# A change to a kernel

A Trainium2 kernel in raw Bass. Each change is traced through the code before it is run; then its result is given, and at the end why.

## The inputs

From the reference program:

~~~python
kernel_name = 'mk_perceiver_d2_seqx_r4_3cf217'
~~~

The reference program's inputs, by name, type and shape:

~~~text
x: float32 [128, 32, 256]
ctx_1024: float32 [128, 257, 256]
mask_BxSxS2_ik1: int32 [128, 32, 257]
L0_xattn_Wq: float32 [256, 256]
L0_xattn_bq: float32 [256]
L0_xattn_Wk: float32 [256, 256]
L0_xattn_bk: float32 [256]
L0_xattn_Wv: float32 [256, 256]
L0_xattn_bv: float32 [256]
L0_xattn_Wo: float32 [256, 256]
L0_xattn_bo: float32 [256]
L0_attn_W_in: float32 [512, 256]
L0_attn_conv_w: float32 [256, 3]
L0_attn_W_x: float32 [96, 256]
L0_attn_W_dt: float32 [256, 64]
L0_attn_b_dt: float32 [256]
L0_attn_A_log: float32 [256, 16]
L0_attn_D_param: float32 [256]
L0_attn_W_C: float32 [256, 16]
L0_attn_W_out: float32 [256, 256]
L0_ffn_w1: float32 [1024, 256]
L0_ffn_b1: float32 [1024]
L0_ffn_w2: float32 [256, 1024]
L0_ffn_b2: float32 [256]
L1_xattn_Wq: float32 [256, 256]
L1_xattn_Wk: float32 [256, 256]
L1_xattn_Wv: float32 [256, 256]
L1_xattn_Wo: float32 [256, 256]
L1_attn_w_qkv: float32 [256, 768]
L1_attn_w_proj: float32 [256, 256]
L1_attn_b_proj: float32 [256]
L1_ffn_switch_w: float32 [256, 8]
L1_ffn_switch_b: float32 [8]
L1_ffn_w1: float32 [8, 256, 1024]
L1_ffn_b1: float32 [8, 1024]
L1_ffn_w2: float32 [8, 1024, 256]
L1_ffn_b2: float32 [8, 256]
~~~

## The kernel

This version passes the check below. Parts that the changes do not touch are left out, as marked.

~~~python
from contextlib import ExitStack
import numpy as np
import concourse.bass as bass
from concourse import mybir
F32 = mybir.dt.float32
F16 = mybir.dt.float16
F8 = mybir.dt.float8e4
BF16 = mybir.dt.bfloat16
I32 = mybir.dt.int32
U32 = mybir.dt.uint32
ALU = mybir.AluOpType
ACT = mybir.ActivationFunctionType
AX = mybir.AxisListType
P = 128
D = 256
NB, T, S2 = 128, 32, 257
TOK = NB * T
NT = TOK // P
H, DH = 16, 16
GB = P // T
C = D // P
EPS = 1e-5
WS = 64.0
PS = 4096.0
BIG = 1.0e30
def wait(eng, sem, value):
    if isinstance(value, int) and value <= 0:
        return
    eng.wait_ge(sem, value)
def split_products(hi_lo_a, hi_lo_b):
    (ah, al), (bh, bl) = hi_lo_a, hi_lo_b
    return [(ah, bh), (ah, bl), (al, bh)]
class Space:
    def __init__(self, nc, ctx, name):
        self.nc, self.ctx, self.name, self.numbers = nc, ctx, name, []
# ... lines 36 to 51 left out
    def sb(self, name, shape, dt):
        return self.ctx.enter_context(self.nc.sbuf_tensor(f"{self.name}_{name}", shape, dt))
    def ps(self, name, shape, dt=F32):
        return self.ctx.enter_context(self.nc.psum_tensor(f"{self.name}_{name}", shape, dt))
    def sem(self, name):
        sem = self.ctx.enter_context(self.nc.semaphore(f"{self.name}_{name}"))
        self.numbers.append(sem.num)
        return sem
# ... lines 60 to 67 left out
        sp = Space(nc, ctx, name)
# ... lines 69 to 72 left out
        block = ctx.enter_context(nc.Block())
        @block.sync
        def _(sync):
            for n, (w, h, _, _) in enumerate(pairs):
                sync.dma_start(stage[n][:], w.rearrange("(c p) o -> p c o", p=h.shape[0])).then_inc(landed[n], 16)
# ... lines 78 to 85 left out
        def _(pool):
            for n, (_, h, lo, _) in enumerate(pairs):
                pool.wait_ge(hi_done, n + 1)
                pool.tensor_tensor(lo[:], stage[n][:], h[:], ALU.subtract).then_inc(lo_done, 1)
            pool.wait_ge(lo_done, len(pairs))
        @block.vector
        def _(dve):
            statistics(dve, xres, norm)
# ... lines 94 to 117 left out
        for _ in range(3):
# ... lines 119 to 124 left out
        self.xres, self.norm, self.done = xres, norm, sp.sem("xn_done")
    def __call__(self, dve, g, out):
        at = bass.ds(g, 1)
        dve.tensor_scalar(out, self.xres[:, bass.ds(g * D, D)], self.norm["mean"][:, at], self.norm["rstd"][:, at],
                          ALU.subtract, ALU.mult).then_inc(self.done, 1)
def cross_attention(nc, d, xres, con, norm, layer):
    soft = layer == 0
    with ExitStack() as ctx:
        sp = Space(nc, ctx, f"x{layer}")
        sb, ps, sem = sp.sb, sp.ps, sp.sem
        pre = f"L{layer}_xattn_"
        W = {k: (sb(f"w{k}h", [P, C, D], F16), sb(f"w{k}l", [P, C, D], F16)) for k in "qkvo"}
# ... lines 137 to 139 left out
        ctx32 = [sb(f"ctx32_{n}", [P, GB, C, S2], F32) for n in range(2)]
        ctxp = [(sb(f"ctxh{n}", [P, GB, C, 256], F16), sb(f"ctxl{n}", [P, GB, C, 256], F16)) for n in range(2)]
        mraw = sb("mraw", [P, GB, S2], I32)
        masked = [sb(f"masked{n}", [P, GB, S2], F32) for n in range(2)]
        xn = sb("xn", [P, D], F32)
        xnp = (sb("xnh", [P, C, P], F16), sb("xnl", [P, C, P], F16))
        qp = (sb("qh", [P, C, P], F16), sb("ql", [P, C, P], F16))
        qbd = [(sb(f"qbdh{n}", [P, GB, C, 8, T], F16), sb(f"qbdl{n}", [P, GB, C, 8, T], F16)) for n in range(2)]
        K = [(sb(f"kh{n}", [P, C, 256], F16), sb(f"kl{n}", [P, C, 256], F16)) for n in range(2)]
        V = [(sb(f"vh{n}", [P, C, 256], F16), sb(f"vl{n}", [P, C, 256], F16)) for n in range(4)]
        kx = [(sb(f"kxh{n}", [P, C, GB], F16), sb(f"kxl{n}", [P, C, GB], F16)) for n in range(2)]
        xk = (sb("xkh", [P, C, 96], F16), sb("xkl", [P, C, 96], F16))
        vx3 = sb("vx3", [96, D], F16)
        vxm = [sb(f"vxm{n}", [96, GB, D], F16) for n in range(2)]
# ... lines 154 to 160 left out
        pT = [(sb(f"pTh{n}", [P, 2, 512], F16), sb(f"pTl{n}", [P, 2, 512], F16)) for n in range(1 if soft else 2)]
        px = [sb(f"px{n}", [P, 96], F32) for n in range(2)]
        px3 = sb("px3", [96, P], F16)
        oT = [sb(f"oT{n}", [P, GB, C, T], F32) for n in range(2)]
        ob = sb("ob", [P, C, P], F32)
        obp = (sb("obh", [P, C, P], F16), sb("obl", [P, C, P], F16))
        psK, psV, psO, psM = ps("psK", [P, 512]), ps("psV", [P, 512]), ps("psO", [P, 512]), ps("psM", [P, 512])
        psS, psT = ps("psS", [P, 1024]), ps("psT", [P, 1024])
        psA = psM[:, 0:256]
        psX = psM[0:96, 256:384]
# ... lines 171 to 173 left out
        SC = 0.25 / (WS * WS)
        PXS = 1.0 if soft else PS
        const_in, bias_ready, px_zeroed = sem("const_in"), sem("bias_ready"), sem("px_zeroed")
        ctx_in = [sem(f"ctx_in{n}") for n in range(2)]
        mask_in, mask_used = sem("mask_in"), sem("mask_used")
        pool_passed, sync_passed = sem("pool_passed"), sem("sync_passed")
        ctx_hi, ctx_split, xk_hi, xk_ready = sem("ctx_hi"), sem("ctx_split"), sem("xk_hi"), sem("xk_ready")
        norm_tile = LayerNorm(sp, xres, norm)
        xnT_mm, xn_hi, xn_lo = sem("xnT_mm"), sem("xn_hi"), sem("xn_lo")
        q_mm, q_hi, q_lo, qbd_ready = sem("q_mm"), sem("q_hi"), sem("q_lo"), sem("qbd_ready")
        vx_mm, vx_hi, vx_lo, vxm_ready = sem("vx_mm"), sem("vx_hi"), sem("vx_lo"), sem("vxm_ready")
        k_mm, k_hi, k_lo = sem("k_mm"), sem("k_hi"), sem("k_lo")
        v_mm, v_hi, v_lo = sem("v_mm"), sem("v_hi"), sem("v_lo")
        s_mm, sx_taken, s_max, nm_ready, dve_passed = (sem(k) for k in ("s_mm", "sx_taken", "s_max", "nm_ready", "dve_passed"))
        exp_done, r_ready, p_norm = sem("exp_done"), sem("r_ready"), sem("p_norm")
        p_main = sem("p_main")
        t_mm, pt_hi, pt_lo, pv_mm = sem("t_mm"), sem("pt_hi"), sem("pt_lo"), sem("pv_mm")
        pxT_mm, px_hi, px_lo, o_full = sem("pxT_mm"), sem("px_hi"), sem("px_lo"), sem("o_full")
        o_part, o_ext, ob_ready, ob_hi, ob_lo = sem("o_part"), sem("o_ext"), sem("ob_ready"), sem("ob_hi"), sem("ob_lo")
        wo_mm, bo_added, x_done = sem("wo_mm"), sem("bo_added"), sem("x_done")
        block = ctx.enter_context(nc.Block())
        def mm_split(eng, out, lhs, rhs, start, stop, lint=False):
# ... lines 196 to 202 left out
        LASTI = NT // 2 - 1
        def run(eng, body):
            body(0)
            with eng.Fori(1, LASTI) as i:
                body(i)
            body(LASTI)
# ... lines 209 to 230 left out
            def body(i):
                for gp in range(2):
                    load(i, gp)
# ... lines 234 to 446 left out
            def output(i, gp):
                g = i * 2 + gp
                pe.wait_ge(ob_lo, g + 1)
                mm_split(pe, psA, [both(obp, lambda o: o[:, c, :]) for c in range(C)],
                         [both(W["o"], lambda w: w[:, c, :]) for c in range(C)], True, True).then_inc(wo_mm, 1)
# ... lines 452 to 485 left out
            def attend(i, c):
                if started(i, c, 2):
                    pv(i, c)
                    if c % 2 == 1:
                        pv257(i, c)
# ... lines 491 to 522 left out
            def hi_xn(i, gp):
                g = i * 2 + gp
                act.wait_ge(xnT_mm, g + 1)
                wait(act, q_mm, g)
                act.activation(xnp[0][:].rearrange("p c t -> p (c t)"), psA, ACT.Copy).then_inc(xn_hi, 1)
# ... lines 528 to 561 left out
            def hi_v(i, c):
                b = i * 8 + c
                act.wait_ge(v_mm, b + 1)
                wait(act, pv_mm, b - 3)
                act.activation(V[c % 4][0][:].rearrange("p a b -> p (a b)"), psV[:], ACT.Copy).then_inc(v_hi, 1)
# ... lines 567 to 636 left out
        def _(dve):
# ... lines 638 to 645 left out
            def ln(i, gp):
                g = i * 2 + gp
                wait(dve, xnT_mm, g)
                norm_tile(dve, g, xn[:])
            def lo_xn(i, gp):
                g = i * 2 + gp
                dve.wait_ge(xn_hi, g + 1)
                dve.tensor_tensor(xnp[1][:].rearrange("p c t -> p (c t)"), psA,
                                  xnp[0][:].rearrange("p c t -> p (c t)"), ALU.subtract).then_inc(xn_lo, 1)
            def lo_q(i, gp):
# ... lines 656 to 698 left out
            def lo_pT(i, c):
# ... lines 700 to 714 left out
            def lo_px(i, c):
                q = i * 4 + (c - 3) // 2
                dve.wait_ge(px_hi, q + 1)
                dve.scalar_tensor_tensor(px3[64:96, :], psX[64:96, :], PXS, px3[64:96, :], ALU.mult, ALU.subtract)\
                    .then_inc(px_lo, 1)
            def lo_k(i, c):
# ... lines 721 to 727 left out
            def lo_v(i, c):
# ... lines 729 to 733 left out
            def extract(i, c):
                q = i * 4 + (c - 3) // 2
                gp, jp = ((c - 2) // 4) % 2, ((c - 2) % GB) // 2
                dve.wait_ge(o_part, q * 3 + 1)
                dst = oT[gp][:, 2 * jp:2 * jp + 2].rearrange("p j c t -> p (j c) t")
                src = psO[:].rearrange("p (n h t) -> p n h t", h=4, t=T)
                for h in range(1, 4):
                    if h > 1:
                        dve.wait_ge(o_part, q * 3 + h)
                    last = dve.scalar_tensor_tensor(dst, src[:, :, h, :], con["mask4"][:, h:h + 1], dst,
                                                    ALU.mult, ALU.add)
                    last.then_inc(o_part if h < 3 else o_ext, 1)
            def lo_ob(i, gp):
                g = i * 2 + gp
                dve.wait_ge(ob_ready, g + 1)
                dve.wait_ge(ob_hi, g + 1)
                dve.tensor_tensor(obp[1][:], ob[:], obp[0][:], ALU.subtract).then_inc(ob_lo, 1)
            def residual(i, gp):
                g = i * 2 + gp
                dve.wait_ge(wo_mm, g + 1)
                if soft:
                    dve.wait_ge(bo_added, g + 1)
                row = xres[:, bass.ds(g * D, D)]
                dve.scalar_tensor_tensor(row, psA, 1.0 / (WS * WS), row, ALU.mult, ALU.add).then_inc(x_done, 1)
# ... lines 758 to 765 left out
            def body(i):
                for c in range(8):
# ... lines 768 to 791 left out
                    if started(i, c, 2 - (not soft)):
                        lo_pT(i, c)
                    lo_v(i, c)
            run(dve, body)
            if soft:
                softmax_max(LASTI, 8)
                recip(LASTI, 8)
            else:
                lo_pT(LASTI, 8)
            extract(LASTI, 7)
            if soft:
                lo_pT(LASTI, 8)
            lo_px(LASTI, 9)
            if soft:
                lo_pT(LASTI, 9)
# ... lines 807 to 812 stand in the diff
    with ExitStack() as ctx:
        sp = Space(nc, ctx, "f0")
        sb, ps, sem = sp.sb, sp.ps, sp.sem
        W1 = (sb("w1h", [P, C, 1024], F16), sb("w1l", [P, C, 1024], F16))
        begin_layer(nc, "f0w", xres, norm, [(d["L0_ffn_w1"], *W1, WS)])
        w2, w2q = sb("w2", [P, HC, D], F32), sb("w2q", [P, HC, D], F8)
        b1 = sb("b1", [P, HC], F32)
        b2, b2q = sb("b2", [P, D], F32), sb("b2q", [P, D], F16)
        xn = sb("xn", [P, D], F32)
        xnp = [(sb(f"xnh{n}", [P, C, SPAN * P], F16), sb(f"xnl{n}", [P, C, SPAN * P], F16)) for n in range(2)]
        hid = [sb(f"hid{n}", [P, HC, SPAN * P], F8) for n in range(2)]
        y16 = [sb(f"y16_{n}", [P, D], F16) for n in range(2)]
        psX = ps("psX", [P, 512])
        psH = [ps(f"psH{n}", [P, 512]) for n in range(4)]
        psY = [ps(f"psY{n}", [P, 512]) for n in range(2)]
        const_in, wq_ready = sem("const_in"), sem("wq_ready")
        norm_tile = LayerNorm(sp, xres, norm)
        xnT_mm, xn_hi, xn_lo = sem("xnT_mm"), sem("xn_hi"), sem("xn_lo")
        act_passed, pe_passed = sem("act_passed"), sem("pe_passed")
        h_mm, h_done, y_mm, y_done, x_done = sem("h_mm"), sem("h_done"), sem("y_mm"), sem("y_done"), sem("x_done")
        block = ctx.enter_context(nc.Block())
        LASTI = NI - 1
        def run(eng, body):
            body(0)
            with eng.Fori(1, LASTI) as i:
                body(i)
            body(LASTI)
        def ahead(i, c):
# ... lines 841 to 844 left out
        def _(sync):
            sync.dma_start(w2[:], d["L0_ffn_w2"].rearrange("(k p) o -> p k o", p=P)).then_inc(const_in, 16)
            sync.dma_start(b1[:], d["L0_ffn_b1"]).then_inc(const_in, 16)
            sync.dma_start(b2[:], d["L0_ffn_b2"].rearrange("(a n) -> a n", a=1).to_broadcast([P, D])).then_inc(const_in, 16)
        @block.tensor
        def _(pe):
            def xnT(i, c):
                n = i * 8 + c
                pe.wait_ge(norm_tile.done, n + 1)
                wait(pe, xn_lo, n)
                for k in range(C):
                    last = pe.transpose(psX[:, k * P:(k + 1) * P], xn[:, k * P:(k + 1) * P], con["ident"][:])
                last.then_inc(xnT_mm, 1)
            def hidden(i, c, k):
                gp = c // SPAN
                pe.wait_ge(xn_lo, i * 8 + (gp + 1) * SPAN)
                done = i * 16 + (gp * HC + k)
                wait(pe, h_done, done - 3)
                prods = [p for cc in range(C) for p in split_products(
# ... lines 864 to 892 left out
        def _(act):
            act.wait_ge(const_in, 48)
            def hi_xn(i, c):
# ... lines 896 to 900 left out
            def relu(i, c, k):
                gp = c // SPAN
                done = i * 16 + (gp * HC + k)
# ... lines 904 to 918 left out
        def _(dve):
# ... lines 920 to 922 left out
            def lo_xn(i, c):
                n, gp, t = i * 8 + c, (c // SPAN) % 2, c % SPAN
                dve.wait_ge(xn_hi, n + 1)
                dve.tensor_tensor(xnp[gp][1][:, :, t * P:(t + 1) * P], psX[:, 0:D].rearrange("p (c t) -> p c t", c=C),
                                  xnp[gp][0][:, :, t * P:(t + 1) * P], ALU.subtract).then_inc(xn_lo, 1)
            def ln(i, c):
                n = i * 8 + c
                wait(dve, xnT_mm, n)
                norm_tile(dve, n, xn[:])
            def residual(i, c):
# ... lines 933 to 937 left out
                row = xres[:, bass.ds(n * D, D)]
# ... lines 939 to 955 left out
def state_space(nc, d, xres, con, norm):
    NS, R, NQ = 16, 64, 4
    HS = NS // 2
    ST = 2 * P
    NST, U = TOK // ST, 4
    YS = 1.0 / 32
    with ExitStack() as ctx:
        sp = Space(nc, ctx, "m0")
        sb, ps, sem = sp.sb, sp.ps, sp.sem
        pre = "L0_attn_"
# ... lines 966 to 973 left out
        xn = sb("xn", [P, 2, D], F32)
        xnp = (sb("xnh", [P, C, ST], F16), sb("xnl", [P, C, ST], F16))
# ... lines 976 to 987 left out
        S = [sb(f"s{q}", [P, HS, ST], F32) for q in range(NQ)]
# ... lines 989 to 992 left out
        psX, psC, psZO, psPB = ps("psX", [P, 512]), ps("psC", [P, 512]), ps("psZO", [P, 512]), ps("psPB", [P, 512])
        psDt, psCm = ps("psDt", [P, 512]), ps("psCm", [P, 512])
        psS = [ps(f"psS{n}", [P, 512]) for n in range(2)]
        const_in, rate_exp, rate_ready, zeroed = sem("const_in"), sem("rate_exp"), sem("rate_ready"), sem("zeroed")
        norm_tile = LayerNorm(sp, xres, norm)
        xnT_mm, xn_hi, xn_lo, xc_mm, z_mm, zs_done = (sem(k) for k in ("xnT_mm", "xn_hi", "xn_lo", "xc_mm", "z_mm", "zs_done"))
# ... lines 999 to 1003 left out
        sync_passed = sem("sync_passed")
        a_done, bx_done, scan_done, s_mm = sem("a_done"), sem("bx_done"), sem("scan_done"), sem("s_mm")
        y_prod, y_done, y_hi, y_lo = sem("y_prod"), sem("y_done"), sem("y_hi"), sem("y_lo")
        o_mm, o_done, x_done = sem("o_mm"), sem("o_done"), sem("x_done")
        block = ctx.enter_context(nc.Block())
        LASTI = NST // U - 1
        def run(eng, body):
            body(0)
            with eng.Fori(1, LASTI) as i:
                body(i)
            body(LASTI)
        def exists(i, c, off):
            return not isinstance(i, int) or 0 <= U * i + c + off < NST
        def flat(t):
            return t[:].rearrange("p c t -> p (c t)")
# ... lines 1019 to 1032 left out
            def body(i):
                for c in range(U):
                    spread_b(i, c)
# ... lines 1036 to 1065 left out
            def part(pair, f):
                return (f(pair[0]), f(pair[1]))
# ... lines 1068 to 1359 left out
def self_attention(nc, d, xres, con, norm):
    ST, NST = 2 * P, NT // 2
    U, V4 = 4, H // 4
    SC = 0.25 / (WS * WS)
    with ExitStack() as ctx:
        sp = Space(nc, ctx, "a1")
        sb, ps, sem = sp.sb, sp.ps, sp.sem
# ... lines 1367 to 1370 left out
        def parts(name, shape, turns):
            return [(sb(f"{name}h{n}", shape, F16), sb(f"{name}l{n}", shape, F16)) for n in range(turns)]
        xn = sb("xn", [P, 2, D], F32)
        (xnp,) = parts("xn", [P, C, ST], 1)
        qp, K = parts("q", [P, C, ST], 2), parts("k", [P, C, ST], 2)
        vp = parts("vp", [P, 2 * D], 2)
        V = parts("v", [P, GB, 2 * D], U)
        qbd = parts("qbd", [P, C, 2 * GB, 4, T], 2)
        prob = [sb(f"prob{n}", [P, V4 * GB, T], F32) for n in range(2)]
        mx, sm, rs = ([sb(f"{k}{n}", [P, V4 * GB], F32) for n in range(2)] for k in ("mx", "sm", "rs"))
        (pT,) = parts("pT", [P, V4, 4 * T], 1)
        o = sb("o", [P, C * GB, T], F32)
        (obp,) = parts("ob", [P, C, P], 1)
        psXV, psQK, psT, psY = (ps(k, [P, 512]) for k in ("psXV", "psQK", "psT", "psY"))
        psS, psO = ps("psS", [P, 2, 512]), ps("psO", [P, 1024])
# ... lines 1386 to 1397 left out
        def run(eng, body):
            body(0)
            with eng.Fori(1, LASTI) as i:
                body(i)
            body(LASTI)
        def exists(i, c, off, per=2):
            return not isinstance(i, int) or 0 <= per * U * i + c + off < per * NST
        def flat(t):
            return t.rearrange("p a b -> p (a b)")
# ... lines 1407 to 1409 left out
        def _(sync):
            sync.dma_start(b_proj[:], d["L1_attn_b_proj"].rearrange("(a n) -> a n", a=1).to_broadcast([P, D]))\
                .then_inc(const_in, 16)
# ... lines 1413 to 1466 left out
            def part(pair, f):
                return (f(pair[0]), f(pair[1]))
# ... lines 1469 to 1486 left out
            def queries(i, c):
                qk(i, c, 0, psQK, k_lo, 0, q_mm)
            def keys(i, c):
                qk(i, c, D, psQK, q_lo, 1, k_mm)
# ... lines 1491 to 1647 left out
            def lo_xn(i, c):
                lo(i, c, xn_hi, xnp, psXV, xn_lo)
            def lo_q(i, c):
                lo(i, c, q_hi, qp[c % 2], psQK, q_lo)
            def lo_k(i, c):
                lo(i, c, k_hi, K[c % 2], psQK, k_lo)
            def lo_v(i, c):
                n = i * U + c
                dve.wait_ge(v_hi, n + 1)
                dve.tensor_tensor(vp[c % 2][1][:], psXV[:], vp[c % 2][0][:], ALU.subtract).then_inc(v_lo, 1)
# ... lines 1658 to 1725 left out
def experts(nc, d, xres, con, norm, out):
    E, F = 8, 1024
    FC = F // P
    SLOTS = (TOK + E * (P - 1)) // P
    PIECE = C * F
    ROW = D + 4
# ... lines 1732 to 1741 left out
def sort_tokens(nc, d, xres, con, norm, W, b1, b2, owner, rows_dram):
    E, SLOTS, PIECE = 8, owner.shape[1], 2048
    ID, ROW = D + 1, D + 4
# ... lines 1745 to 1780 left out
        def run(eng, body, first=0):
            body(first)
            with eng.Fori(first + 1, first + LASTI) as i:
                body(i)
            body(first + LASTI)
# ... lines 1786 to 1871 left out
            def ln(i, c):
                t = i * U + c
                wait(dve, xnT_mm, t - 1)
                norm_tile(dve, t, xn[c % 2])
# ... lines 1876 to 1957 left out
            def body(i):
                for c in range(U):
                    put(i, c)
# ... lines 1961 to 1963 left out
def expert_tiles(nc, con, W, b1, b2, owner, rows_dram, out):
    SLOTS, PIECE, FC, U = owner.shape[1], 2048, 8, 8
    PROB, ID, MEAN, RSTD, ROW = D, D + 1, D + 2, D + 3, D + 4
    with ExitStack() as ctx:
# ... lines 1968 to 1988 left out
        def run(eng, body):
            body(0)
            with eng.Fori(1, LASTI) as i:
                body(i)
            body(LASTI)
        def exists(i, c, off):
            return not isinstance(i, int) or 0 <= i * U + c + off < SLOTS
        def at(i, c, off):
            return i + (c + off) // U, (c + off) % U
# ... lines 1998 to 2000 left out
        def _(sync):
            def load(i, c):
                s = i * U + c
                wait_apart(sync, put[c], i * 16, passed)
                sync.dma_start(row[c][:], rows_dram[bass.ds(s * P, P)]).then_inc(row_in[c], 16)
            def body(i):
                for c in range(U):
                    if exists(i, c, 0):
                        load(i, c)
            run(sync, body)
        @block.tensor
        def _(pe):
# ... lines 2013 to 2033 left out
            def outputs(i, c, e):
# ... lines 2035 to 2037 left out
                prods = [p for k in range(FC) for p in split_products(
# ... lines 2039 to 2056 left out
        def _(act):
            def hi_xn(i, c):
# ... lines 2059 to 2117 left out
        def _(dve):
            def normalise(i, c):
# ... lines 2120 to 2122 left out
                dve.tensor_scalar(xn[c % 2][:], row[c][:, 0:D], row[c][:, MEAN:MEAN + 1], row[c][:, RSTD:RSTD + 1],
                                  ALU.subtract, ALU.mult).then_inc(xn_done, 1)
            def lo_xn(i, c):
                s = i * U + c
                dve.wait_ge(xn_hi, s + 1)
                dve.tensor_tensor(xnp[c % 2][1][:].rearrange("p c t -> p (c t)"), psX[:, 0:D],
                                  xnp[c % 2][0][:].rearrange("p c t -> p (c t)"), ALU.subtract).then_inc(xn_lo, 1)
            def lo_hid(i, c, half):
                s = i * U + c
                dve.wait_ge(hid_hi, s * 2 + (half + 1))
# ... lines 2133 to 2135 left out
            def finish(i, c):
# ... lines 2137 to 2140 left out
                dve.scalar_tensor_tensor(yb[:], psY[c % 2][:, 0:D], 1.0 / WS, b2[:, bass.ds(e * D, D)],
                                         ALU.mult, ALU.add).then_inc(y_taken, 1)
# ... lines 2143 to 2162 left out
def program(nc, d, out, phases):
    with ExitStack() as ctx:
        sp = Space(nc, ctx, "all")
        xres = sp.sb("xres", [P, NT * D], F32)
        con = {"ident": sp.sb("ident", [P, P], F32), "mask8": sp.sb("mask8", [P, 8], F16),
# ... lines 2168 to 2170 left out
        con_in, x_in, x_out = sp.sem("con_in"), sp.sem("x_in"), sp.sem("x_out")
        with nc.Block() as block:
            @block.sync
            def _(sync):
                sync.dma_start(xres[:].rearrange("p (g f) -> p g f", f=D),
                               d["x"].rearrange("(g p) f -> p g f", p=P)).then_inc(x_in, 16)
                for name, tile in con.items():
                    sync.dma_start(tile[:], d["con_" + name]).then_inc(con_in, 16)
                sync.wait_ge(x_in, 16)
                sync.wait_ge(con_in, 16 * len(con))
        for phase in phases:
            LAYERS[phase](nc, d, xres, con, norm, out)
        if phases[-1] == "e1":
            return
        with nc.Block() as block:
            @block.sync
            def _(sync):
                sync.dma_start(out[0:TOK].rearrange("(g p) f -> p g f", p=P),
                               xres[:].rearrange("p (g f) -> p g f", f=D)).then_inc(x_out, 16)
                sync.wait_ge(x_out, 16)
LAYERS = {
# ... lines 2192 to 2198 stand in the diff
ORDER = ("x0", "m0", "f0", "x1", "a1", "e1")
def constants():
    p = np.arange(P)
    mask8 = (p[:, None] // DH == np.arange(8)[None, :]).astype(np.float16)
    mask4 = ((p[:, None] % 64) // DH == np.arange(4)[None, :]).astype(np.float32)
# ... lines 2204 to 2209 stand in the diff
    router = {"rt_tri": (p[:, None] < p[None, :]).astype(np.float32), "rt_ones": np.ones((P, P), np.float32),
# ... lines 2211 to 2223 stand in the diff
              "L1_xattn_Wq", "L1_xattn_Wk", "L1_xattn_Wv", "L1_xattn_Wo"):
        a[k] = a[k].T
    for k in ("L0_xattn_bq", "L0_xattn_bk", "L0_xattn_bv"):
        a[k] = a[k].reshape(-1, P).T
    for k in ("L0_attn_b_dt", "L0_attn_D_param"):
        a[k] = a[k].reshape(-1, P).T
    for k in ("L0_attn_conv_w", "L0_attn_A_log"):
        a[k] = a[k].reshape(C, P, -1).transpose(1, 0, 2)
    wdt, wc = a.pop("L0_attn_W_dt"), a.pop("L0_attn_W_C")
    a["L0_attn_W_dtC"] = np.concatenate([wdt, np.zeros_like(wc), wc])
    a["L0_ffn_b1"] = a["L0_ffn_b1"].reshape(-1, P).T
    w1, w2 = a.pop("L1_ffn_w1"), a.pop("L1_ffn_w2")
    E = w1.shape[0]
    w1, w2 = w1.reshape(E, C, P, -1), w2.reshape(E, -1, P, D)
    a["L1_ffn_w"] = np.stack([w.transpose(0, 2, 1, 3).reshape(E, P, -1) for w in (w1, w2)], 1).reshape(2 * E, P, -1)
# ... lines 2239 to 2252 left out
~~~

## The check

Each version is built for the chip and then run in the instruction-level simulator with its race detector on. The run must end, and the outputs must be finite and agree with the reference within bounds. A version can fail by a data race, a semaphore race, a deadlock, NaN or inf, wrong values, a read of memory that it has not written, or a refusal by the build. The simulator fills memory that was never written with NaN and refuses most reads of bytes that still belong to an earlier tile. The race detector takes semaphore waits and drains, with what follows from them, as order. Queue order serves between TensorE's matmuls and transposes, except in the row-tile case below; on another engine it does not order a compute instruction's write after an earlier compute instruction's read, whatever the distance. It also counts as data races, when nothing orders them, two engines on one PSUM bank and 32-partition quadrant, reads included; two matmuls from different row tiles of one tiling mode into one bank and quadrant; and two Pool instructions in which different Q7 cores both read or both write the same 16 partitions, the cores being counted from each operand's start partition. A wait on an engine's compute instruction covers its earlier compute instructions. Most reads of SBUF or PSUM bytes last written under another tensor's name are refused, padding included.

## Change 1, to the kernel above

~~~diff
--- before.py
+++ after.py
@@ -807,6 +807,465 @@
             extract(LASTI, 9)
             lo_ob(LASTI, 1)
             residual(LASTI, 1)
+def sigmoid_attention(nc, d, xres, con, norm):
+    RG, LAST = 2, S2 - 1
+    SC = 0.25 / (WS * WS)
+    with ExitStack() as ctx:
+        sp = Space(nc, ctx, "x1")
+        sb, ps, sem = sp.sb, sp.ps, sp.sem
+        pre = "L1_xattn_"
+        W = {k: (sb(f"w{k}h", [P, C, D], F16), sb(f"w{k}l", [P, C, D], F16)) for k in "qkvo"}
+        begin_layer(nc, "x1w", xres, norm, [(d[pre + "W" + k], *W[k], WS) for k in "qkvo"])
+        def parts(name, shape, turns):
+            return [(sb(f"{name}h{n}", shape, F16), sb(f"{name}l{n}", shape, F16)) for n in range(turns)]
+        ctx32 = [sb(f"ctx32_{n}", [P, GB, C, LAST], F32) for n in range(2)]
+        ctxp = parts("ctx", [P, GB, C, LAST], 2)
+        last32 = sb("last32", [P, C, NB], F32)
+        (lastp,) = parts("last", [P, C, NB], 1)
+        kx = sb("kx", [P, C, NB], F32)
+        (vxp,) = parts("vx", [P, D], 1)
+        vxr = [sb(f"vxr{n}", [64, GB, D], F16) for n in range(2)]
+        vxm = [sb(f"vxm{n}", [64, GB, D], F16) for n in range(2)]
+        own_head, head_sum = sb("own_head", [64, D], F16), sb("head_sum", [P, C, 64], F32)
+        xn = sb("xn", [P, D], F32)
+        (xnp,), (qp,) = parts("xn", [P, C, P], 1), parts("q", [P, C, P], 1)
+        qx = sb("qx", [P, C, P], F32)
+        qbd = parts("qbd", [P, C, GB, 4, T], 2)
+        K, V = parts("k", [P, C, LAST], 4), parts("v", [P, 2, D], 4)
+        pT = parts("pT", [P, RG, 2, C * P], 4)
+        px32 = sb("px32", [64, P], F32)
+        px3 = [sb(f"px3_{n}", [64, P], F16) for n in range(2)]
+        oT = [sb(f"oT{n}", [P, C, GB, T], F32) for n in range(2)]
+        (obp,) = parts("ob", [P, C, P], 1)
+        vx_dram = nc.dram_tensor("x1_vx", (2, NB, D), F16, kind="Internal").ap()
+        psK, psV, psO, psM = ps("psK", [P, 512]), ps("psV", [P, 512]), ps("psO", [P, 512]), ps("psM", [P, 512])
+        psS = [ps(f"psS{n}", [P, RG * 512]) for n in range(2)]
+        psA, psX = psM[:, 0:256], psM[0:64, 256:384]
+        const_in, ctx_in = sem("const_in"), [sem(f"ctx_in{n}") for n in range(2)]
+        vx_out, vxr_in = sem("vx_out"), [sem(f"vxr_in{n}") for n in range(2)]
+        pool_passed, sync_passed = sem("pool_passed"), sem("sync_passed")
+        last_hi, last_lo, kx_mm, kx_done, vx_mm, vx_hi, vx_lo = (sem(k) for k in (
+            "last_hi", "last_lo", "kx_mm", "kx_done", "vx_mm", "vx_hi", "vx_lo"))
+        ctx_hi, ctx_split, vxm_ready = sem("ctx_hi"), sem("ctx_split"), sem("vxm_ready")
+        norm_tile = LayerNorm(sp, xres, norm)
+        xnT_mm, xn_hi, xn_lo = sem("xnT_mm"), sem("xn_hi"), sem("xn_lo")
+        q_mm, q_hi, q_lo, qx_done, qbd_ready = (sem(k) for k in ("q_mm", "q_hi", "q_lo", "qx_done", "qbd_ready"))
+        px_mm, px_sig, px_hi, px_lo = (sem(k) for k in ("px_mm", "px_sig", "px_hi", "px_lo"))
+        k_mm, k_hi, k_lo, v_mm, v_hi, v_lo = (sem(k) for k in ("k_mm", "k_hi", "k_lo", "v_mm", "v_hi", "v_lo"))
+        s_mm, sig_done, pt_hi, pt_lo, pv_mm = (sem(k) for k in ("s_mm", "sig_done", "pt_hi", "pt_lo", "pv_mm"))
+        o_part, o_ext, ob_hi, ob_lo, wo_mm, x_done = (sem(k) for k in (
+            "o_part", "o_ext", "ob_hi", "ob_lo", "wo_mm", "x_done"))
+        block = ctx.enter_context(nc.Block())
+        LASTI = NT // 2 - 1
+        def run(eng, body):
+            body(0)
+            with eng.Fori(1, LASTI) as i:
+                body(i)
+            body(LASTI)
+        def exists(i, c, off):
+            return not isinstance(i, int) or 0 <= i * 8 + c + off < NB
+        def at(i, c, off):
+            return i + (c + off) // 8, (c + off) % 8
+        def flat(t):
+            return t[:].rearrange("p a b -> p (a b)")
+        def heads(t):
+            return t[:].rearrange("p (n h t) -> p n h t", h=4, t=T)
+        def own_cols(h):
+            return psO[:].rearrange("p (c j h t) -> p c j h t", c=C, h=4, t=T)[:, :, :, h, :]
+        def pair_of(t, jp):
+            return t[:, :, 2 * jp:2 * jp + 2, :]
+        @block.sync
+        def _(sync):
+            sync.dma_start(last32[:], d["ctxLast"]).then_inc(const_in, 16)
+            sync.dma_start(own_head[:], d["x1_own_head"]).then_inc(const_in, 16)
+            sync.dma_start(head_sum[:], d["x1_head_sum"]).then_inc(const_in, 16)
+            def load(i, gp):
+                g = i * 2 + gp
+                wait_apart(sync, ctx_split, (g - 1) * GB, sync_passed)
+                sync.dma_start(ctx32[gp][:], d["ctxT"][bass.ds(g, 1)].rearrange("a p j c s -> (a p) j c s")[:, :, :, 0:LAST])\
+                    .then_inc(ctx_in[gp], 16)
+            def load_vx(i, gp):
+                g = i * 2 + gp
+                wait_apart(sync, vxm_ready, g - 1, sync_passed)
+                for r in range(4):
+                    src = vx_dram[r % 2:r % 2 + 1, bass.ds(g * GB, GB), :].to_broadcast([16, GB, D])
+                    sync.dma_start(vxr[gp][16 * r:16 * r + 16], src).then_inc(vxr_in[gp], 16)
+            load(0, 0)
+            load(0, 1)
+            sync.wait_ge(vx_lo, 1)
+            for k in range(2):
+                sync.dma_start(vx_dram[k], vxp[k][:]).then_inc(vx_out, 16)
+            sync.wait_ge(vx_out, 32)
+            def body(i):
+                for gp in range(2):
+                    if not (isinstance(i, int) and i == 0):
+                        load(i, gp)
+                    load_vx(i, gp)
+            run(sync, body)
+        @block.gpsimd
+        def _(pool):
+            def split(i, gp, j):
+                g = i * 2 + gp
+                hi, lo = ctxp[gp]
+                b = g * GB + j
+                wait_apart(pool, ctx_in[gp], i * 16 + 16, pool_passed)
+                wait_apart(pool, v_mm, b - 7, pool_passed)
+                src = ctx32[gp][:, j]
+                pool.tensor_scalar(hi[:, j], src, 1.0, 1.0, ALU.mult, ALU.mult).then_inc(ctx_hi, 1)
+                pool.wait_ge(ctx_hi, b + 1)
+                pool.tensor_tensor(lo[:, j], src, hi[:, j], ALU.subtract).then_inc(ctx_split, 1)
+            def spread(i, gp):
+                g = i * 2 + gp
+                pool.wait_ge(q_lo, g + 1)
+                wait(pool, s_mm, (g - 1) * GB)
+                for k in range(2):
+                    src = qp[k][:].rearrange("p c (j q) -> p (c j) q", q=T)
+                    pool.tensor_tensor(
+                        qbd[gp][k][:].rearrange("p c j h q -> p (c j) h q"),
+                        src.unsqueeze(2).to_broadcast([P, C * GB, 4, T]),
+                        con["mask4h"][:].unsqueeze(1).unsqueeze(3).to_broadcast([P, C * GB, 4, T]), ALU.mult)\
+                        .then_inc(qbd_ready, 1)
+            def own_rows(i, gp):
+                g = i * 2 + gp
+                wait_apart(pool, vxr_in[gp], (i + 1) * 64, pool_passed)
+                wait_apart(pool, pv_mm, (g - 1) * GB, pool_passed)
+                pool.tensor_tensor(vxm[gp][:], vxr[gp][:], own_head[:].unsqueeze(1).to_broadcast([64, GB, D]), ALU.mult)\
+                    .then_inc(vxm_ready, 1)
+            split(0, 0, 0)
+            split(0, 0, 1)
+            spread(0, 0)
+            split(0, 0, 2)
+            split(0, 0, 3)
+            pool.wait_ge(const_in, 48)
+            own_rows(0, 0)
+            def body(i):
+                for c in range(8):
+                    j = c % 4
+                    if not exists(i, c - j, 4):
+                        continue
+                    after = (i + c // 4, 1 - c // 4)
+                    split(*after, j)
+                    if j == 2:
+                        spread(*after)
+                    if j == 3:
+                        own_rows(*after)
+            run(pool, body)
+        @block.tensor
+        def _(pe):
+            def products(out, lhs, rhs):
+                prods = [p for a, b in zip(lhs, rhs) for p in split_products(a, b)]
+                for m, (a, b) in enumerate(prods):
+                    last = pe.matmul(out, a, b, start=m == 0, stop=m == len(prods) - 1)
+                return last
+            def part(pair, f):
+                return (f(pair[0]), f(pair[1]))
+            def last_keys():
+                pe.wait_ge(last_lo, 1)
+                for h in range(C):
+                    last = products(psK[:, h * NB:(h + 1) * NB],
+                                    [part(W["k"], lambda w: w[:, cc, h * P:(h + 1) * P]) for cc in range(C)],
+                                    [part(lastp, lambda x: x[:, cc, :]) for cc in range(C)])
+                last.then_inc(kx_mm, 1)
+                products(psV[:, 0:D], [part(lastp, lambda x: x[:, cc, :]) for cc in range(C)],
+                         [part(W["v"], lambda w: w[:, cc, :]) for cc in range(C)]).then_inc(vx_mm, 1)
+            def xnT(i, gp):
+                g = i * 2 + gp
+                pe.wait_ge(norm_tile.done, g + 1)
+                wait(pe, x_done, g - 2)
+                wait(pe, px_sig, g)
+                for c in range(C):
+                    last = pe.transpose(psA[:, c * P:(c + 1) * P], xn[:, c * P:(c + 1) * P], con["ident"][:])
+                last.then_inc(xnT_mm, 1)
+            def queries(i, gp):
+                g = i * 2 + gp
+                pe.wait_ge(xn_lo, g + 1)
+                for h in range(C):
+                    last = products(psA[:, h * P:(h + 1) * P],
+                                    [part(W["q"], lambda w: w[:, c, h * P:(h + 1) * P]) for c in range(C)],
+                                    [part(xnp, lambda x: x[:, c, :]) for c in range(C)])
+                last.then_inc(q_mm, 1)
+            def last_scores(i, gp):
+                g = i * 2 + gp
+                pe.wait_ge(qx_done, g + 1)
+                wait(pe, px_sig, g)
+                for c in range(C):
+                    last = pe.matmul(psX, head_sum[:, c, :], qx[:, c, :], start=c == 0, stop=c == C - 1)
+                last.then_inc(px_mm, 1)
+            def output(i, gp):
+                g = i * 2 + gp
+                pe.wait_ge(ob_lo, g + 1)
+                if not isinstance(i, int) or g + 2 < NT:
+                    pe.wait_ge(q_lo, g + 3)
+                    pe.wait_ge(qx_done, g + 3)
+                    pe.wait_ge(px_sig, g + 3)
+                products(psA, [part(obp, lambda o: o[:, c, :]) for c in range(C)],
+                         [part(W["o"], lambda w: w[:, c, :]) for c in range(C)]).then_inc(wo_mm, 1)
+            def turn(i, c):
+                j, ahead = c % 4, (i + c // 4, 1 - c // 4)
+                if j < 3 and exists(i, c - j, 4):
+                    (xnT, queries, last_scores)[j](*ahead)
+                if j == 3 and exists(i, c, -7):
+                    output(i - (1 - c // 4), 1 - c // 4)
+            def keys(i, c):
+                b, j, gp = i * 8 + c, c % GB, c // 4
+                pe.wait_ge(ctx_split, b + 1)
+                if isinstance(i, int) and b == 0:
+                    pe.wait_ge(kx_done, 1)
+                wait(pe, k_lo, b)
+                for h in range(C):
+                    last = products(psK[:, h * LAST:(h + 1) * LAST],
+                                    [part(W["k"], lambda w: w[:, cc, h * P:(h + 1) * P]) for cc in range(C)],
+                                    [part(ctxp[gp], lambda x: x[:, j, cc, :]) for cc in range(C)])
+                last.then_inc(k_mm, 1)
+            def values(i, c):
+                b, j, gp = i * 8 + c, c % GB, c // 4
+                if isinstance(i, int) and b == 0:
+                    pe.wait_ge(vx_lo, 1)
+                wait(pe, v_lo, b)
+                for kt in range(2):
+                    last = products(psV[:, kt * D:(kt + 1) * D],
+                                    [part(ctxp[gp], lambda x: x[:, j, cc, kt * P:(kt + 1) * P]) for cc in range(C)],
+                                    [part(W["v"], lambda w: w[:, cc, :]) for cc in range(C)])
+                last.then_inc(v_mm, 1)
+            def scores(i, c):
+                b, j, gp = i * 8 + c, c % GB, c // 4
+                if j == 0:
+                    pe.wait_ge(qbd_ready, i * 4 + 2 * (gp + 1))
+                pe.wait_ge(k_lo, b + 1)
+                wait(pe, pt_lo, b - 1)
+                for kt in range(2):
+                    for half in range(C):
+                        for k, q in ((0, 0), (0, 1), (1, 0)):
+                            for r in range(RG):
+                                rows = slice(64 * r, 64 * r + 64)
+                                to = r * 512 + kt * 256 + half * P
+                                last = pe.matmul(psS[c % 2][:, to:to + P],
+                                                 K[c % 4][k][rows, half, kt * P:(kt + 1) * P],
+                                                 qbd[gp][q][rows, half, j].rearrange("p h q -> p (h q)"),
+                                                 start=(k, q) == (0, 0), stop=(k, q) == (1, 0))
+                last.then_inc(s_mm, 1)
+            def attend(i, c):
+                b, j, gp = i * 8 + c, c % GB, c // 4
+                pe.wait_ge(v_lo, b + 1)
+                pe.wait_ge(pt_lo, b + 1)
+                if j % 2 == 0:
+                    wait(pe, o_ext, i * 4 + c // 2)
+                if j == 0:
+                    pe.wait_ge(vxm_ready, i * 2 + (gp + 1))
+                    pe.wait_ge(px_lo, i * 2 + (gp + 1))
+                for kt in range(2):
+                    for half in range(C):
+                        to = (half * 2 + j % 2) * P
+                        for v, p in ((0, 0), (0, 1), (1, 0)):
+                            for r in range(RG):
+                                pe.matmul(psO[64 * r:64 * r + 64, to:to + P],
+                                          V[c % 4][v][:, kt, half * P + 64 * r:half * P + 64 * r + 64],
+                                          pT[c % 4][p][:, r, kt, half * P:(half + 1) * P],
+                                          start=j % 2 == 0 and kt == 0 and half == 0 and (v, p) == (0, 0), stop=False,
+                                          skip_group_check=True)
+                for half in range(C):
+                    to = (half * 2 + j % 2) * P
+                    last = pe.matmul(heads(psO)[:, half * 2 + j % 2], vxm[gp][:, j, half * P:(half + 1) * P],
+                                     px3[gp][:, j * T:(j + 1) * T].unsqueeze(1).to_broadcast([64, 4, T]),
+                                     start=False, stop=True, skip_group_check=True)
+                last.then_inc(pv_mm, 1)
+            last_keys()
+            xnT(0, 0)
+            keys(0, 0)
+            queries(0, 0)
+            keys(0, 1)
+            last_scores(0, 0)
+            values(0, 0)
+            def body(i):
+                for c in range(8):
+                    scores(i, c)
+                    if exists(i, c, 2):
+                        keys(*at(i, c, 2))
+                    turn(i, c)
+                    if exists(i, c, -2):
+                        attend(*at(i, c, -2))
+                    if exists(i, c, 1):
+                        values(*at(i, c, 1))
+            run(pe, body)
+            attend(LASTI, 6)
+            attend(LASTI, 7)
+            output(LASTI, 1)
+        @block.scalar
+        def _(act):
+            def hi_xn(i, gp):
+                g = i * 2 + gp
+                act.wait_ge(xnT_mm, g + 1)
+                wait(act, q_mm, g)
+                act.activation(flat(xnp[0]), psA, ACT.Copy).then_inc(xn_hi, 1)
+            def hi_q(i, gp):
+                g = i * 2 + gp
+                act.wait_ge(q_mm, g + 1)
+                wait(act, qbd_ready, g * 2)
+                act.activation(flat(qp[0]), psA, ACT.Copy).then_inc(q_hi, 1)
+            def last_probs(i, gp):
+                g = i * 2 + gp
+                act.wait_ge(px_mm, g + 1)
+                wait(act, px_lo, g)
+                act.activation(px32[:], psX, ACT.Sigmoid, scale=SC).then_inc(px_sig, 1)
+                act.wait_ge(px_sig, g + 1)
+                wait(act, pv_mm, (g - 1) * GB)
+                act.activation(px3[gp][:], px32[:], ACT.Copy, scale=PS).then_inc(px_hi, 1)
+            def probs(i, c):
+                b = i * 8 + c
+                act.wait_ge(s_mm, b + 1)
+                act.activation(psS[c % 2][:], psS[c % 2][:], ACT.Sigmoid, scale=SC).then_inc(sig_done, 1)
+            def hi_pT(i, c):
+                b = i * 8 + c
+                act.wait_ge(sig_done, b + 1)
+                wait(act, pv_mm, b - 3)
+                act.activation(pT[c % 4][0][:].rearrange("p r k n -> p (r k n)"), psS[c % 2][:], ACT.Copy, scale=PS)\
+                    .then_inc(pt_hi, 1)
+            def hi_k(i, c):
+                b = i * 8 + c
+                act.wait_ge(k_mm, b + 1)
+                wait(act, s_mm, b - 3)
+                act.activation(flat(K[c % 4][0]), psK[:], ACT.Copy).then_inc(k_hi, 1)
+            def hi_v(i, c):
+                b = i * 8 + c
+                act.wait_ge(v_mm, b + 1)
+                wait(act, pv_mm, b - 3)
+                act.activation(flat(V[c % 4][0]), psV[:], ACT.Copy).then_inc(v_hi, 1)
+            def extract(i, c):
+                gp, jp = c // 4, c % 4 // 2
+                act.wait_ge(pv_mm, i * 8 + c + 2)
+                act.activation(pair_of(oT[gp], jp), own_cols(0), ACT.Copy,
+                               scale=con["mask4"][:, 0:1]).then_inc(o_part, 1)
+            def hi_ob(i, gp):
+                g = i * 2 + gp
+                act.wait_ge(o_ext, (g + 1) * 2)
+                wait(act, wo_mm, g)
+                act.activation(flat(obp[0]), oT[gp][:].rearrange("p c j t -> p (c j t)"), ACT.Copy, scale=1.0 / PS).then_inc(ob_hi, 1)
+            act.wait_ge(const_in, 48)
+            act.activation(lastp[0][:], last32[:], ACT.Copy).then_inc(last_hi, 1)
+            act.wait_ge(kx_mm, 1)
+            act.activation(flat(kx), psK[:, 0:C * NB], ACT.Copy).then_inc(kx_done, 1)
+            act.wait_ge(vx_mm, 1)
+            act.activation(vxp[0][:], psV[:, 0:D], ACT.Copy).then_inc(vx_hi, 1)
+            hi_xn(0, 0)
+            hi_k(0, 0)
+            hi_q(0, 0)
+            hi_k(0, 1)
+            last_probs(0, 0)
+            def body(i):
+                for c in range(8):
+                    j, ahead = c % 4, (i + c // 4, 1 - c // 4)
+                    if c % 2 == 0 and exists(i, c, -4):
+                        extract(*at(i, c, -4))
+                    hi_v(i, c)
+                    probs(i, c)
+                    hi_pT(i, c)
+                    if j == 2 and exists(i, c, -6):
+                        hi_ob(i - (1 - c // 4), 1 - c // 4)
+                    if exists(i, c, 2):
+                        hi_k(*at(i, c, 2))
+                    if j < 3 and exists(i, c - j, 4):
+                        (hi_xn, hi_q, last_probs)[j](*ahead)
+            run(act, body)
+            extract(LASTI, 4)
+            extract(LASTI, 6)
+            hi_ob(LASTI, 1)
+        @block.vector
+        def _(dve):
+            def ln(i, gp):
+                g = i * 2 + gp
+                wait(dve, xnT_mm, g)
+                norm_tile(dve, g, xn[:])
+            def lo_xn(i, gp):
+                g = i * 2 + gp
+                dve.wait_ge(xn_hi, g + 1)
+                dve.tensor_tensor(flat(xnp[1]), psA, flat(xnp[0]), ALU.subtract).then_inc(xn_lo, 1)
+            def lo_q(i, gp):
+                g = i * 2 + gp
+                dve.wait_ge(q_hi, g + 1)
+                dve.tensor_tensor(flat(qp[1]), psA, flat(qp[0]), ALU.subtract).then_inc(q_lo, 1)
+                wait(dve, px_mm, g)
+                for c in range(C):
+                    last = dve.tensor_tensor(
+                        qx[:, c, :].rearrange("p (j q) -> p j q", q=T),
+                        psA[:, c * P:(c + 1) * P].rearrange("p (j q) -> p j q", q=T),
+                        kx[:, c, bass.ds(g * GB, GB)].unsqueeze(2).to_broadcast([P, GB, T]), ALU.mult)
+                last.then_inc(qx_done, 1)
+            def lo_px(i, gp):
+                g = i * 2 + gp
+                dve.wait_ge(px_hi, g + 1)
+                dve.scalar_tensor_tensor(px3[gp][32:64, :], px32[32:64, :], PS, px3[gp][32:64, :], ALU.mult, ALU.subtract)\
+                    .then_inc(px_lo, 1)
+            def lo_pT(i, c):
+                b = i * 8 + c
+                dve.wait_ge(pt_hi, b + 1)
+                wait(dve, pv_mm, b - 3)
+                dve.scalar_tensor_tensor(pT[c % 4][1][:].rearrange("p r k n -> p (r k n)"), psS[c % 2][:], PS,
+                                         pT[c % 4][0][:].rearrange("p r k n -> p (r k n)"), ALU.mult, ALU.subtract)\
+                    .then_inc(pt_lo, 1)
+            def lo_k(i, c):
+                b = i * 8 + c
+                dve.wait_ge(k_hi, b + 1)
+                wait(dve, s_mm, b - 3)
+                dve.tensor_tensor(flat(K[c % 4][1]), psK[:], flat(K[c % 4][0]), ALU.subtract).then_inc(k_lo, 1)
+            def lo_v(i, c):
+                b = i * 8 + c
+                dve.wait_ge(v_hi, b + 1)
+                wait(dve, pv_mm, b - 3)
+                dve.tensor_tensor(flat(V[c % 4][1]), psV[:], flat(V[c % 4][0]), ALU.subtract).then_inc(v_lo, 1)
+            def extract(i, c):
+                q = i * 4 + c // 2
+                gp, jp = c // 4, c % 4 // 2
+                dst = pair_of(oT[gp], jp)
+                for h in range(1, 4):
+                    dve.wait_ge(o_part, q * 3 + h)
+                    last = dve.scalar_tensor_tensor(dst, own_cols(h), con["mask4"][:, h:h + 1], dst,
+                                                    ALU.mult, ALU.add)
+                    last.then_inc(o_part if h < 3 else o_ext, 1)
+            def lo_ob(i, gp):
+                g = i * 2 + gp
+                dve.wait_ge(ob_hi, g + 1)
+                dve.scalar_tensor_tensor(flat(obp[1]), oT[gp][:].rearrange("p c j t -> p (c j t)"), 1.0 / PS, flat(obp[0]),
+                                         ALU.mult, ALU.subtract)\
+                    .then_inc(ob_lo, 1)
+            def residual(i, gp):
+                g = i * 2 + gp
+                dve.wait_ge(wo_mm, g + 1)
+                row = xres[:, bass.ds(g * D, D)]
+                dve.scalar_tensor_tensor(row, psA, 1.0 / (WS * WS), row, ALU.mult, ALU.add).then_inc(x_done, 1)
+            dve.wait_ge(last_hi, 1)
+            dve.tensor_tensor(lastp[1][:], last32[:], lastp[0][:], ALU.subtract).then_inc(last_lo, 1)
+            ln(0, 0)
+            dve.wait_ge(vx_hi, 1)
+            dve.tensor_tensor(vxp[1][:], psV[:, 0:D], vxp[0][:], ALU.subtract).then_inc(vx_lo, 1)
+            lo_xn(0, 0)
+            ln(0, 1)
+            lo_k(0, 0)
+            dve.wait_ge(kx_done, 1)
+            lo_q(0, 0)
+            lo_k(0, 1)
+            lo_px(0, 0)
+            def body(i):
+                for c in range(8):
+                    j, ahead = c % 4, (i + c // 4, 1 - c // 4)
+                    if c % 2 == 0 and exists(i, c, -4):
+                        extract(*at(i, c, -4))
+                    lo_v(i, c)
+                    lo_pT(i, c)
+                    if j == 2 and exists(i, c, -6):
+                        lo_ob(i - (1 - c // 4), 1 - c // 4)
+                    if exists(i, c, 2):
+                        lo_k(*at(i, c, 2))
+                    if j < 3 and exists(i, c - j, 4):
+                        (lo_xn, lo_q, lo_px)[j](*ahead)
+                    if j == 3 and exists(i, c, -7):
+                        residual(i - (1 - c // 4), 1 - c // 4)
+                    if j == 3 and exists(i, c, 5):
+                        ln(i + 1, c // 4)
+            run(dve, body)
+            extract(LASTI, 4)
+            extract(LASTI, 6)
+            lo_ob(LASTI, 1)
+            residual(LASTI, 1)
 def quantized_ffn(nc, d, xres, con, norm):
     SPAN, HC = 4, 8
     NI = NT // 8
@@ -2192,7 +2651,7 @@
     "x0": lambda nc, d, x, con, norm, out: cross_attention(nc, d, x, con, norm, 0),
     "m0": lambda nc, d, x, con, norm, out: state_space(nc, d, x, con, norm),
     "f0": lambda nc, d, x, con, norm, out: quantized_ffn(nc, d, x, con, norm),
-    "x1": lambda nc, d, x, con, norm, out: cross_attention(nc, d, x, con, norm, 1),
+    "x1": lambda nc, d, x, con, norm, out: sigmoid_attention(nc, d, x, con, norm),
     "a1": lambda nc, d, x, con, norm, out: self_attention(nc, d, x, con, norm),
     "e1": lambda nc, d, x, con, norm, out: experts(nc, d, x, con, norm, out),
 }
@@ -2204,6 +2663,9 @@
     r = np.arange(96) % 32
     vmask = ((r[:, None, None] < 16) & (r[:, None, None] // 4 == np.arange(GB)[None, :, None])
              & (r[:, None, None] % 4 == np.arange(D)[None, None, :] // 64)).astype(np.float16)
+    row, col = np.arange(64), np.arange(D)
+    own_head = ((row[:, None] < 48) & (row[:, None] % 16 == col[None, :] // DH)).astype(np.float16)
+    head_sum = np.ascontiguousarray(own_head.astype(np.float32).T.reshape(C, P, 64).transpose(1, 0, 2))
     pos = np.arange(T, dtype=np.float32) * np.float32((1.0 + np.sqrt(5.0)) / 2.0) % np.float32(1.0)
     phi = np.log(np.exp(-np.abs(pos[:, None] - pos[None, :])) + np.float32(1e-8)).astype(np.float32)
     slots, tiles = (TOK + 8 * (P - 1)) // P, np.arange(NT + 1)
@@ -2211,13 +2673,14 @@
               "rt_desc": np.tile(8.0 - np.arange(8), (P, 1)).astype(np.float32),
               "rt_slot": np.tile(np.arange(slots), (P, 1)).astype(np.float32),
               "rt_tokid": (tiles[None, :] * P + p[:, None]).astype(np.int32)}
-    return {**router, "con_mask4h": mask4.astype(np.float16), "con_row4": (p[:, None] // T == np.arange(GB)[None, :]).astype(np.float32),
+    return {**router, "x1_own_head": own_head, "x1_head_sum": head_sum, "con_mask4h": mask4.astype(np.float16), "con_row4": (p[:, None] // T == np.arange(GB)[None, :]).astype(np.float32),
             "con_phi": np.tile(phi, (P // T, 1)),
             "con_ident": np.eye(P, dtype=np.float32), "con_mask8": mask8, "con_mask4": mask4, "con_vmask": vmask}
 def layouts(inputs):
     a = {k: np.asarray(v) for k, v in inputs.items()}
     ctx = a.pop("ctx_1024")
     a["ctxT"] = ctx.transpose(0, 2, 1).reshape(NT, GB, C, P, S2).transpose(0, 3, 1, 2, 4)
+    a["ctxLast"] = ctx[:, S2 - 1, :].T.reshape(C, P, NB).transpose(1, 0, 2)
     a["mask"] = a.pop("mask_BxSxS2_ik1")
     a["x"] = a["x"].reshape(TOK, D)
     for k in ("L0_attn_W_in", "L0_attn_W_x", "L0_attn_W_dt", "L0_attn_W_C", "L0_attn_W_out", "L0_ffn_w1", "L0_ffn_w2",
~~~

### Trace

1. The hunks in order.
 - New `sigmoid_attention`: split weights, `ctx32`/`ctxp` of 256 keys, last-key tensors `last32`, `lastp`, `kx`, `vxp`, `vx_dram`, `vxr`, `vxm`; PSUM `psK`, `psV`, `psO`, `psM`, two `psS`; its own semaphores and five engine programs.
 - The `LAYERS` entry "x1" calls it.
 - Constants gain `own_head` and `head_sum`.
 - Inputs gain `x1_own_head` and `x1_head_sum`.
 - `layouts` gains `ctxLast`.

2. Space. PSUM: four tensors of one bank plus two of 1024 fp32 (two banks each) make exactly 8. SBUF: weights 8192 B, ctx 32768, K and V 16384, `pT` 16384, `qbd` 8192, `vxr`+`vxm` 8192, the rest about 13 KB. With `xres` at 32768 that is near 140 KB, well below 208 KB.

3. Are the last-key inputs written first? `ctxLast` is [P, C, NB], as `last32`. ACT waits `const_in, 48`, all three DMAs; DVE follows through `last_hi`, PE through `last_lo`, Pool by its own wait. `kx` reaches DVE by `dve.wait_ge(kx_done, 1)`. Both halves of `vxp` are stored after `vx_lo`, which follows `vx_hi`, and `sync.wait_ge(vx_out, 32)` precedes the DRAM reads. The Trainium skill's DMA page asks for the full count, and this is it.

4. Does the 64-row product give the last key's share? `vxr` row groups hold hi, lo, hi, lo. `px3` rows 0-31 hold p hi, rows 32-63 p lo. Rows 0-47 give hi·hi, hi·lo, lo·hi; `row[:, None] < 48` zeroes the fourth. `head_sum` gives each row its head's 16 features; rows 48-63 become sigmoid(0), finite, times zero. Scaling: `qx` carries WS², removed by SC; `px3` carries PS and `vxm` WS, as the main term. `hi_ob` and `lo_ob` divide by PS, `residual` by WS². The values agree.

5. Main scores. Rows 64r hold four heads; `qbd` masks with `(p % 64)//16 == h`. The output column is `r*512 + kt*256 + half*128`, read back through `pT[..., r, kt, half...]`. Could two row tiles meet in a bank? r=0 writes bank 0 of `psS[c % 2]`, r=1 bank 1, so no. Each group of three ends before the next start in that bank.

6. `psO` accumulation. The start is true for both r at j even, kt=0, half=0, v=p=0. By the PSUM page, `first_mm` clears the bank on the quadrants written: r=0 clears quadrants 0-1, r=1 clears 2-3. Every other column's first write finds clear bits and overwrites; later ones add. At j odd no start clears the finished columns. The `vxm` matmul has 64 contraction rows at partition 0 and no partner in another row tile writes `psO`. `own_cols(h)` then picks (c, j, h, t) correctly.

7. `psM` holds `psA` and `psX` in one bank: can engines collide? For tile g: transpose, ACT `hi_xn`, DVE `lo_xn`, queries after `xn_lo`, ACT `hi_q`, DVE `lo_q` and `qx`. `last_scores` waits `qx_done`, ACT reads `psX`, and the next `xnT` waits `px_sig, g`. Output at i=1, c=3 is g=1 and waits for counts 4, the ahead tile g=3 being the fourth: correct. At c=7, g=2 waits 5, ahead tile 4. `xnT` of g=3 at i=1, c=0 waits `x_done` 1, residual 0: the latest output. At c=4 g=4 waits 2, residual 1: correct.

8. The last trip skips the guard at g=30 (30+2 < 32 is false). Does residual 29 still read `psA`? Output 30 waits `ob_lo` 31; DVE runs `lo_ob(15, 0)` at c=6, after residual 29 at c=3, and a wait covers earlier instructions. Output 31 waits `ob_lo` 32, issued after residual 30. Closed.

9. Ring slots. `hi_k` at b=4 waits `s_mm` 1, scores(0) done; `hi_v` and `hi_pT` at b=4 wait `pv_mm` 1. Scores(2) waits `pt_lo` 1. Split at b=8 waits `v_mm` 1, and keys(0) precedes values(0) on PE. `load` g=2 waits `ctx_split` 4; `load_vx` g=2 waits `vxm_ready` 1. `qp[0]` at g waits `qbd_ready` 2g, two increments per spread; `qbd` waits `s_mm` 4(g-1). `px32` waits `px_lo` g; `px3` and `vxm` wait `pv_mm` 4(g-1). All match the slot counts. `wait_apart` is left out, so its inner form is not checked.

10. `o_part` is raised by two engines: can ACT's next increment satisfy DVE early? For pair q the values are 3q+1 (ACT), 3q+2, 3q+3 (DVE). ACT's pair q+1 waits `pv_mm`, whose attend at even j waits `o_ext` q+1, after DVE's last. No semaphore race. For `oT` reuse, ACT writing pair 2g follows attend(4g+1), which needed `pt_lo` 4g+2; DVE issued that after `lo_ob(g-2)`. Ordered.

11. Is there a deadlock in the prologue? Pool splits 0 and 1, then `spread(0, 0)` waits `q_lo` 1. PE needs only split 0 for keys(0,0) before queries; ACT order is `hi_xn, hi_k, hi_q`; DVE order `lo_xn, ln(0,1), lo_k, lo_q`. `q_lo` is raised before the wait on `px_mm`, which is skipped at g=0. Vx waits: `vx_lo` comes from DVE before `lo_xn`; ACT makes `vx_hi` before `hi_xn`. `own_rows(0,0)` gets its DMA after `vx_lo`. No cycle.

12. Middle trip, block b. PE: scores(b), keys(b+2), turn, attend(b-2), values(b+1). Attend at b=4 trip is block 2, needs `o_ext` 1; ACT and DVE extract pair 0 at the start of trip 4, needing `pv_mm` 2 from trip 3. Values(b+1) needs `lo_v(b)`, which needs no later PE work. `hi_ob` at c=2 needs `o_ext` 4i, whose last extract starts the same trip. At c=3 output needs `ob_lo`, `q_lo` and `px_sig` of trips c=1, 2. `ln(i+1, 0)` at c=3 feeds `xnT` at c=4. The tail handles blocks 126 and 127 and pairs 62 and 63.

13. Operands. GpSimd touches only SBUF and starts at partition 0. DVE's `lo_px` starts all operands at 32. Each VectorE instruction has at most one PSUM input and PSUM writes are fp32. The in-place Sigmoid is followed by a wait on `sig_done`. Matmul outputs stay within a bank. `mask4h` was already in the constants; the `con` line that holds it is left out.

14. Weighing. No printed line gives a race, stale slot, cycle or wrong factor. The riskiest new access is `psX` sharing `psM` with `psA`, closed for `last_scores` and `xnT` by `pe.wait_ge(qx_done, g + 1)` and `wait(pe, px_sig, g)`. What remains is hidden: `wait_apart` and whether layer 1 had a mask. The forecast is a pass.

Verdict before the run: it passes the check (chance of passing: 84 in 100).

### Result

The version passed the check. It also gave the right result on a Trainium2 chip.

## Why change 1 passed

A near version failed with a data race:

~~~text
PsumBankConflict: PSUM bank conflict (core 0): PE WRITE(x1_psM) and the earlier Activation READ(x1_psM) both use PSUM bank 3, partitions 0-31, and nothing orders them: the earlier instruction is Activation instruction #2403 and engine PE is only synchronized with Activation instructions through #2402.
Prior Instruction I-13991 : ACT Activation wait:S[x1_px_mm]>=1 out=[dt.float32@x1_px32_set:[[128, 64], [1, 128]]] in=[dt.float32@x1_psM_set+256:[[512, 64], [1, 128]], 0, 0.00006103515625, 0] func=ActivationFunctionType.Sigmoid  update:S[x1_px_sig]++1
[cut]
~~~

From that version to this one:

~~~diff
--- before.py
+++ after.py
@@ -973,4 +973,5 @@
                 pe.wait_ge(norm_tile.done, g + 1)
                 wait(pe, x_done, g - 2)
+                wait(pe, px_sig, g)
                 for c in range(C):
                     last = pe.transpose(psA[:, c * P:(c + 1) * P], xn[:, c * P:(c + 1) * P], con["ident"][:])
@@ -997,4 +998,5 @@
                     pe.wait_ge(q_lo, g + 3)
                     pe.wait_ge(qx_done, g + 3)
+                    pe.wait_ge(px_sig, g + 3)
                 products(psA, [part(obp, lambda o: o[:, c, :]) for c in range(C)],
                          [part(W["o"], lambda w: w[:, c, :]) for c in range(C)]).then_inc(wo_mm, 1)
~~~

The weakest place is `psM`: `psA` and `psX` are slices of one 2 KiB bank, so PE, ACT and DVE must never overlap there, whatever the columns. The PSUM skill page gives that rule per bank and quadrant, reads included.

ACT's `last_probs` reads `psX` after `px_mm` and raises `px_sig`. The next PE writes to the bank are the transposes of `xnT` and the product in `output`. In this version `wait(pe, px_sig, g)` holds `xnT` for tile g until the g earlier Sigmoid reads are done, and `pe.wait_ge(px_sig, g + 3)` holds `output` until the read for tile g+2, the tile ahead, is done.

The near version lacks both lines. Its message names a PE write to `x1_psM` against the Sigmoid that waits `x1_px_mm` >= 1, the read for tile 0, with PE synchronized only through the ACT instruction before it. The PE instruction is not named; it is likely the transpose of `xnT` for tile 1, whose other wait, `norm_tile.done`, does not cover that read. `output` was exposed in the same way: `q_lo` and `qx_done` cover DVE's work, and ACT's only up to `hi_q`. That second conflict alone was not run.

The trace in hindsight. The forecast was right. Steps 7 and 14 decided it: they name the shared bank and quote `wait(pe, px_sig, g)`; the guard in `output` is only covered by its counts, "waits for counts 4". Step 8 is right that the guard is skipped at g=30; by then `px_sig` 32 was already reached, since `output` for g=29 waits for g+3 = 32, so the last Sigmoid read is covered too. Steps 9 and 13 rested on left-out lines, the body of `wait_apart` and the `con` line that holds `mask4h`; the pass settles both for the simulator, and the correct chip run supports the values. The doubt in step 14 about a mask for layer 1 is settled by the agreement with the reference.

To carry over. When two slices of one PSUM bank share a 32-partition quadrant and serve different steps, list every engine's access to the bank and check that each PE write is ordered after every engine's last read of either slice, not only of the slice it overwrites.
